# A change to a kernel

A Trainium2 kernel in raw Bass. Each change is traced through the code before it is run; then its result is given, and at the end why.

## The inputs

From the reference program:

~~~python
kernel_name = 'mk_sandwich_d2_jaxref_r8_f50fb9'
~~~

The reference program's inputs, by name, type and shape:

~~~text
L0_attn_hidden_states: float32 [4, 256, 512]
L0_attn_in_proj_w: float32 [512, 2048]
L0_attn_conv_w: float32 [1024, 4]
L0_attn_conv_b: float32 [1024]
L0_attn_x_proj_w: float32 [64, 1024]
L0_attn_dt_proj_w: float32 [1024, 32]
L0_attn_dt_bias: float32 [1024]
L0_attn_A_log: float32 [1024, 16]
L0_attn_D_param: float32 [1024]
L0_attn_out_proj_w: float32 [512, 1024]
L0_attn_dt_ln_w: float32 [32]
L0_attn_B_ln_w: float32 [16]
L0_attn_C_ln_w: float32 [16]
L0_ffn_W_base: float32 [512, 512]
L0_ffn_b_base: float32 [512]
L0_ffn_W_gate: float32 [8, 512]
L0_ffn_W_thr: float32 [512]
L0_ffn_b_thr: float32 [1]
L0_ffn_A_w: float32 [8, 16, 512]
L0_ffn_B_w: float32 [8, 512, 16]
L1_attn_norm_w: float32 [512]
L1_attn_in_proj_w: float32 [18560, 512]
L1_attn_conv_w: float32 [10240, 4]
L1_attn_conv_b: float32 [10240]
L1_attn_dt_bias: float32 [128]
L1_attn_A_log: float32 [128]
L1_attn_Dp: float32 [128]
L1_attn_gnorm_w: float32 [8192]
L1_attn_out_proj_w: float32 [512, 8192]
L1_ffn_w1: float32 [1792, 512]
L1_ffn_w1_scale: float32 [14, 4]
L1_ffn_w3: float32 [1792, 512]
L1_ffn_w3_scale: float32 [14, 4]
L1_ffn_w2: float32 [512, 1792]
L1_ffn_w2_scale: float32 [4, 14]
~~~

## The kernel

This version passes the check below. Parts that the changes do not touch are left out, as marked.

~~~python
from contextlib import ExitStack
import concourse.bass as bass
from concourse import mybir
F32 = mybir.dt.float32
F32R = mybir.dt.float32r
ALU = mybir.AluOpType
ACT = mybir.ActivationFunctionType
AX_X = mybir.AxisListType.X
P = 128
BATCH, SEQ, DM = 4, 256, 512
TOK = BATCH * SEQ
MT = TOK // P
KD = DM // P
HALF = 512
NH = TOK // HALF
BPH = HALF // SEQ
LN_EPS = 1e-5
DIN, NST, RNK, TAPS = 1024, 16, 32, 4
CD = DIN // P
NX = RNK + 2 * NST
# ... lines 21 to 24 left out
NHEAD, HP, NG, NS = 128, 64, 8, 128
# ... lines 26 to 33 left out
class Chain:
    def __init__(self, eng, sem, base=0):
        self.eng, self.sem, self.base, self.n = eng, sem, base, 0
# ... lines 37 to 40 left out
    def wait(self, n=None):
        self.eng.wait_ge(self.sem, self.base + (self.n if n is None else n))
# ... lines 43 to 49 left out
def build(nc, I, out):
    with ExitStack() as top:
        sems = {}
        def sem(name):
            if name not in sems:
                sems[name] = top.enter_context(nc.semaphore(name))
            return sems[name]
        def scope():
            return ExitStack()
        def sb(ctx, name, shape, dt=F32):
            return ctx.enter_context(nc.sbuf_tensor(name, shape, dt))
        def banks(ctx, name, n):
            return [ctx.enter_context(nc.psum_tensor(f"{name}{i}", [P, HALF], F32)) for i in range(n)]
        x_tok = I["x"].rearrange("(m p) d -> p m d", p=P)
        out_tok = out.rearrange("(m p) d -> p m d", p=P)
        bc_dram = nc.dram_tensor("bc_rows", [2 * NST, TOK], F32, kind="Internal").ap()
        acs_dram = nc.dram_tensor("acs_rows", [2, NHEAD, TOK], F32, kind="Internal").ap()
# ... lines 67 to 73 left out
        def norm_stage(tag, x, o, load_x, xT, rms, keep, quant=False):
            with scope() as c:
# ... lines 76 to 87 left out
                s_chain, s_var, s_sd, s_h = sem("norm_dve"), sem("norm_var"), sem("norm_sd"), sem("norm_h_ready")
# ... lines 89 to 97 left out
                with nc.Block() as block:
                    @block.sync
                    def _(sp):
# ... lines 101 to 108 left out
                        if xT is None:
                            for m in range(MT):
                                sp.wait_ge(s_h, m0 + m + 1)
# ... lines 112 to 114 left out
                    def _(dve):
                        ch = Chain(dve, s_chain, n0["chain"])
                        def normalise(src, dst, n, last=None):
                            for m in range(MT):
                                if n == 0 and load_x:
                                    dve.wait_ge(s_x, 16 * MT)
                                ch.mark(dve.bn_stats(st[:, m, :], src[:, m, :]))
# ... lines 122 to 127 left out
                            for m in range(MT):
                                i = dve.tensor_scalar(dst[:, m, :], src[:, m, :], mv[:, m, 0:1], rs[:, m:m + 1],
                                                      ALU.subtract, ALU.mult)
                                last(i) if last else ch.mark(i)
                            if not last:
                                ch.wait()
                        n = 0
                        if o is not None:
# ... lines 136 to 139 left out
                            for m in range(MT):
                                i = dve.tensor_tensor(x[:, m, :], x[:, m, :], o[:, m, :], ALU.add)
                                if xT is None:
                                    i.then_inc(s_h, 1)
# ... lines 144 to 152 left out
                        normalise(x, h, n, (lambda i: i.then_inc(s_h, 1)) if direct else None)
                        if rms:
                            for m in range(MT):
                                dve.tensor_tensor_reduce(sq[:], h[:, m, :], h[:, m, :], 1.0, 0.0, ALU.mult,
# ... lines 157 to 162 left out
                            for m in range(MT):
                                dve.tensor_scalar(h2[:, m, :], h[:, m, :], rs[:, m:m + 1], None,
                                                  ALU.mult).then_inc(s_h, 1)
                            dve.wait_ge(s_x, 16 * ((MT if load_x else 0) + 1))
                        if quant:
# ... lines 168 to 170 left out
                            ch.link(dve.tensor_scalar(fl(qs), fl(qa), 1.0 / FP8_MAX, Q_EPS, ALU.mult, ALU.add))
                            ch.link(dve.reciprocal(fl(qr), fl(qs)))
                            for m in range(MT):
                                for b in range(KD):
                                    i = dve.tensor_scalar(h[:, m, b * QB:(b + 1) * QB], h[:, m, b * QB:(b + 1) * QB],
                                                          qr[:, m, b:b + 1], qs[:, m, b:b + 1], ALU.mult, ALU.mult)
                                i.then_inc(s_h, 1)
                        norm_counts["chain"] += ch.n
                        for m in range(MT):
                            dve.wait_ge(s_hi, m0 + m + 1)
                            src = tb[m][:].rearrange("p (k t) -> p k t", k=KD)
                            hi = xT[0][:, :, m * P:(m + 1) * P]
                            lo = xT[1][:, :, m * P:(m + 1) * P]
                            if rms:
                                for k in range(KD):
                                    i = dve.scalar_tensor_tensor(
                                        out=lo[:, k, :], in0=src[:, k, :], scalar=nw[:, k:k + 1],
                                        in1=hi[:, k, :].bitcast(F32), op0=ALU.mult, op1=ALU.subtract)
                            else:
                                i = dve.tensor_tensor(lo, src, hi.bitcast(F32), ALU.subtract)
                            i.then_inc(s_lo, 1)
                    @block.scalar
                    def _(act):
# ... lines 194 to 203 left out
                        for m in range(MT):
                            act.wait_ge(s_t, m0 + m + 1)
                            src = tb[m][:].rearrange("p (k t) -> p k t", k=KD)
                            hi = xT[0][:, :, m * P:(m + 1) * P]
                            if rms:
                                for k in range(KD):
                                    i = act.activation(hi[:, k, :], src[:, k, :], ACT.Copy, scale=nw[:, k:k + 1])
                            else:
                                i = act.activation(hi, src, ACT.Copy)
                            i.then_inc(s_hi, 1)
                    @block.tensor
                    def _(pe):
                        if xT is None:
                            return
                        for m in range(MT):
                            pe.wait_ge(s_h, m0 + m + 1)
# ... lines 220 to 289 left out
def conv_half(dve, ch, cv, src, w, b):
    c3 = cv.rearrange("p (b t) -> p b t", t=SEQ)
    s3 = src.rearrange("p (b t) -> p b t", t=SEQ)
    ch.link(dve.tensor_scalar(cv, src, w[:, TAPS - 1:TAPS], b, ALU.mult, ALU.add))
    for s in range(1, TAPS):
        i = dve.scalar_tensor_tensor(out=c3[:, :, s:], in0=s3[:, :, :SEQ - s], scalar=w[:, TAPS - 1 - s:TAPS - s],
                                     in1=c3[:, :, s:], op0=ALU.mult, op1=ALU.add)
# ... lines 297 to 301 left out
def scan_in_proj(nc, sem, sb, banks, I, xT, xc, sz):
    with ExitStack() as c:
# ... lines 304 to 308 left out
        cv = [sb(c, f"ip_cv{i}", [P, HALF]) for i in range(NH)]
# ... lines 310 to 314 left out
        with nc.Block() as block:
# ... lines 316 to 324 left out
            def _(pool):
                pool.sem_inc(s_lo, 2)
                with pool.Fori(0, CD // 2) as i:
                    for q in range(2):
# ... lines 329 to 331 left out
                        pool.tensor_scalar(wh[q][:], ws[q][:], 1.0, 0.0, ALU.mult, ALU.add).then_inc(s_hi, 1)
# ... lines 333 to 336 left out
            def _(pe):
                pe.sem_inc(s_proj, 8)
                with pe.Fori(0, CD // 2) as i:
                    for q in range(2):
                        pe.wait_ge(s_lo, i * 2 + (q + 3))
                        for j in range(4):
                            pe.wait_ge(s_cv if j < 2 else s_sz, i * 4 + (2 * q + j % 2 + 1))
                            n0 = P * (j // 2)
                            t0 = HALF * (j % 2)
                            for k in range(KD):
                                last = mm3(pe, pb[4 * q + j][:],
                                           (wh[q][:, k, n0:n0 + P], wl[q][:, k, n0:n0 + P]),
                                           (xT[0][:, k, t0:t0 + HALF], xT[1][:, k, t0:t0 + HALF]),
                                           k == 0, k == KD - 1)
                            last.then_inc(s_proj, 1)
# ... lines 352 to 365 left out
            def _(act):
                act.sem_inc(s_sx, 2)
                act.sem_inc(s_sz, 4)
                with act.Fori(0, CD // 2) as i:
                    for q in range(2):
                        for j in range(2):
                            act.wait_ge(s_cv, i * 4 + (2 * q + j + 5))
                            act.wait_ge(s_tab, 32)
                            act.activation(xc[:, bass.ds(i * 2 + q, 1), j * HALF:(j + 1) * HALF],
                                           cv[j][:].unsqueeze(1), ACT.Silu).then_inc(s_sx, 1)
                        for j in range(2):
                            act.wait_ge(s_proj, i * 8 + (4 * q + j + 11))
                            act.wait_ge(s_tab, 32)
                            act.activation(sz[:, bass.ds(i * 2 + q, 1), j * HALF:(j + 1) * HALF],
                                           pb[4 * q + 2 + j][:].unsqueeze(1), ACT.Silu).then_inc(s_sz, 1)
def scan_params(nc, sem, sb, banks, I, xc, dt, cst, eps, bc_dram):
    with ExitStack() as c:
        R = RNK + 2 * NST
# ... lines 384 to 394 left out
        pq = banks(c, "sp_pq", 2)
        pd = banks(c, "sp_pd", 4)
        s_in, s_pp, s_cp, s_sq, s_ss = sem("sp_in"), sem("sp_proj"), sem("sp_copied"), sem("sp_sq"), sem("sp_sums")
        s_sd, s_rs, s_bcn, s_out = sem("sp_sd"), sem("sp_rs"), sem("sp_normed"), sem("sp_bc_out")
        s_pd, s_act, s_ln, s_dt = sem("sp_dtproj"), sem("sp_act"), sem("sp_ln"), sem("sp_dt")
        with nc.Block() as block:
            @block.sync
            def _(sp):
                for t, n in ((xp, "x_proj"), (dp, "dt_proj"), (db, "dt_bias0"), (lw, "ln_w0")):
                    sp.dma_start(t[:], I[n]).then_inc(s_in, 16)
                sp.wait_ge(s_bcn, 2)
                sp.dma_start(bc_dram, bcn[RNK:R, :]).then_inc(s_out, 16)
                sp.wait_ge(s_out, 16)
            @block.tensor
            def _(pe):
                pe.wait_ge(s_in, 64)
                for h in range(NH):
                    for k in range(CD):
                        i = pe.matmul(pp[h][0:R, :], xp[:, k, :], xc[:, k, h * HALF:(h + 1) * HALF],
                                      start=k == 0, stop=k == CD - 1)
                    i.then_inc(s_pp, 1)
                for h in range(NH):
                    pe.wait_ge(s_sq, h + 1)
                    pe.matmul(pq[h][0:R, :], cst[0:R, C_BLK:C_BLK + R], sq[:, h * HALF:(h + 1) * HALF],
                              start=True, stop=True).then_inc(s_ss, 1)
                pe.wait_ge(s_bcn, 2)
                for k in range(CD):
                    for h in range(NH):
                        n = 2 * k + h
                        if n >= 4:
                            pe.wait_ge(s_act, 2 * (n - 3))
                        pe.matmul(pd[n % 4][:], dp[:, k * P:(k + 1) * P], bcn[0:RNK, h * HALF:(h + 1) * HALF],
                                  start=True, stop=True).then_inc(s_pd, 1)
            @block.vector
            def _(dve):
                for h in range(NH):
                    dve.wait_ge(s_pp, h + 1)
                    dve.tensor_copy(p0[:, h * HALF:(h + 1) * HALF], pp[h][0:R, :]).then_inc(s_cp, 1)
                for h in range(NH):
                    t = slice(h * HALF, (h + 1) * HALF)
                    dve.wait_ge(s_sd, h + 1)
                    dve.reciprocal(rs[:, t], sd[:, t]).then_inc(s_rs, 1)
                    dve.wait_ge(s_rs, h + 1)
                    dve.scalar_tensor_tensor(out=bcn[:, t], in0=p0[:, t], scalar=lw[:, 0:1], in1=rs[:, t],
                                             op0=ALU.mult, op1=ALU.mult).then_inc(s_bcn, 1)
                for k in range(CD):
                    dve.wait_ge(s_ln, k + 1)
                    dve.tensor_tensor(dt[:, k, :], dt[:, k, :], rl[:, k, :], ALU.add).then_inc(s_dt, 1)
                dve.wait_ge(s_dt, CD)
            @block.scalar
            def _(act):
                for h in range(NH):
                    t = slice(h * HALF, (h + 1) * HALF)
                    act.wait_ge(s_cp, h + 1)
                    act.activation(sq[:, t], p0[:, t], ACT.Square).then_inc(s_sq, 1)
                act.wait_ge(s_in, 64)
                for h in range(NH):
                    t = slice(h * HALF, (h + 1) * HALF)
                    act.wait_ge(s_ss, h + 1)
                    act.activation(sd[:, t], pq[h][0:R, :], ACT.Sqrt, bias=eps[0:R, 1:2],
                                   scale=cst[0:R, C_INV:C_INV + 1]).then_inc(s_sd, 1)
                for k in range(CD):
                    for h in range(NH):
                        t = slice(h * HALF, (h + 1) * HALF)
                        n = 2 * k + h
                        act.wait_ge(s_pd, n + 1)
                        act.activation(dt[:, k, t], pd[n % 4][:], ACT.Abs, bias=db[:, k:k + 1]).then_inc(s_act, 1)
                        act.activation(rl[:, k, t], pd[n % 4][:], ACT.Relu, bias=db[:, k:k + 1]).then_inc(s_act, 1)
                act.wait_ge(s_act, 4 * CD)
                for k in range(CD):
                    act.activation(dt[:, k, :], dt[:, k, :], ACT.Exp, scale=-1.0).then_inc(s_act, 1)
                for k in range(CD):
                    act.wait_ge(s_act, 4 * CD + k + 1)
                    act.activation(dt[:, k, :], dt[:, k, :], ACT.Ln, bias=eps[:, 3:4]).then_inc(s_ln, 1)
def selective_scan(nc, sem, sb, banks, I, xc, dt, ident, bc_dram):
    RA = 4
    with ExitStack() as c:
        bcb = sb(c, "ss_bc", [P, 2 * NST, HALF])
        al = sb(c, "ss_al", [P, CD, NST])
        na = sb(c, "ss_na", [P, CD, NST])
# ... lines 475 to 480 stand in the diff
        u, = banks(c, "ss_u", 1)
        yb, = banks(c, "ss_y", 1)
        s_in = sem("ss_in")
        s_bc = [sem(f"ss_bc_in{i}") for i in range(NST // 4)]
# ... lines 485 to 492 stand in the diff
        def tiles(eng, body):
            with eng.Fori(0, CD - 1) as k:
                body(k, False)
            body(CD - 1, True)
        with nc.Block() as block:
            @block.sync
            def _(sp):
                sp.dma_start(al[:], I["a_log0"]).then_inc(s_in, 16)
                sp.dma_start(dd[:], I["d_0"]).then_inc(s_in, 16)
# ... lines 502 to 508 stand in the diff
                            src = bc_dram[r:r + BR, half * HALF:(half + 1) * HALF]
                            sp.dma_start(bcb[:, r:r + BR, :], src.partition_broadcast(P)).then_inc(s_bc[r0 // BR], 16)
            @block.scalar
            def _(act):
                act.wait_ge(s_in, 32)
                act.activation(al[:], al[:], ACT.Exp).then_inc(s_a, 1)
                act.wait_ge(s_a, 1)
                act.activation(na[:], al[:], ACT.Copy, scale=-1.0).then_inc(s_a, 1)
                act.wait_ge(s_a, 2)
                act.wait_ge(s_z, RA)
                for half in range(NH):
                    t = slice(half * HALF, (half + 1) * HALF)
                    def decay(k, n):
                        act.wait_ge(s_h, k * NST + (half * UH + n + 1))
                        act.wait_ge(s_a, 2)
                        src = dt[:, bass.ds(k, 1), t].rearrange("p a (b t) -> p (a b) t", t=SEQ)
                        act.activation(da[n % RA][:].rearrange("p (b t) -> p b t", t=SEQ)[:, :, 1:],
# ... lines 526 to 544 stand in the diff
                act.wait_ge(s_fin, NH * CD)
            @block.vector
            def _(dve):
                dve.sem_inc(s_h, RA)
                for i in range(RA):
                    dve.memset(da[i][:].rearrange("p (b t) -> p b t", t=SEQ)[:, :, 0:1], 0.0).then_inc(s_z, 1)
                dve.wait_ge(s_in, 32)
# ... lines 552 to 581 stand in the diff
            def _(pool):
                pool.sem_inc(s_pr, RA)
                for half in range(NH):
# ... lines 585 to 590 stand in the diff
                            pool.tensor_tensor(pr[n % 2][:], hh[n % RA][:], bcb[:, NST + n, :], ALU.mult
                                               ).then_inc(s_pr, 1)
            @block.tensor
            def _(pe):
                pe.sem_inc(s_y, 2)
                for half in range(NH):
                    t = slice(half * HALF, (half + 1) * HALF)
                    with pe.Fori(0, CD) as k:
                        base = k * NST + half * UH
                        pe.wait_ge(s_dg, k + (half * CD + 1))
                        pe.matmul(yb[:], dg[:], xc[:, bass.ds(k, 1), t].rearrange("p a t -> p (a t)"),
                                  start=True, stop=False).then_inc(s_y, 1)
                        for n in range(NST):
                            pe.wait_ge(s_pr, base + (RA + n + 1))
                            pe.matmul(yb[:], ident, pr[n % 2][:], start=False, stop=n == NST - 1
                                      ).then_inc(s_y, 1)
def scan_out_proj(nc, sem, sb, banks, I, xc, sz, o):
    with ExitStack() as c:
        wo = sb(c, "op_w", [P, CD, DM])
        wh = sb(c, "op_wh", [P, CD, DM], F32R)
        wl = sb(c, "op_wl", [P, CD, DM], F32R)
        yh = [sb(c, f"op_yh{i}", [P, TOK], F32R) for i in range(CD)]
        yl = [sb(c, f"op_yl{i}", [P, TOK], F32R) for i in range(2)]
        ob = banks(c, "op_b", MT)
        s_w, s_o, s_c, s_y, s_hi, s_lo, s_wh, s_wl = (sem("op_w_in"), sem("op_mm"), sem("op_copied"), sem("op_y"),
                                                      sem("op_hi"), sem("op_lo"), sem("op_w_hi"), sem("op_w_lo"))
        with nc.Block() as block:
            @block.sync
            def _(sp):
                for k in range(CD):
                    sp.dma_start(wo[:, k, :], I["w_out0"][:, k, :]).then_inc(s_w, 16)
            @block.gpsimd
            def _(pool):
                pool.wait_ge(s_w, 16 * CD)
                for k in range(CD):
                    pool.wait_ge(s_wh, k + 1)
                    pool.tensor_tensor(wl[:, k, :], wo[:, k, :], wh[:, k, :].bitcast(F32), ALU.subtract
                                       ).then_inc(s_wl, 1)
            @block.tensor
            def _(pe):
                for k in range(CD):
                    pe.wait_ge(s_lo, k + 1)
                    pe.wait_ge(s_wl, k + 1)
                    for m in range(MT):
                        r = slice(m * P, (m + 1) * P)
                        i = mm3(pe, ob[m][:], (yh[k][:, r], yl[k % 2][:, r]), (wh[:, k, :], wl[:, k, :]),
                                k == 0, k == CD - 1)
                        if k == CD - 1 or m == MT - 1:
                            i.then_inc(s_o, 1)
            @block.scalar
            def _(act):
                for k in range(CD):
                    if k == 0:
                        act.wait_ge(s_w, 16 * CD)
                    act.activation(wh[:, k, :], wo[:, k, :], ACT.Copy).then_inc(s_wh, 1)
                    act.wait_ge(s_y, k + 1)
                    act.activation(yh[k][:], xc[:, k, :], ACT.Copy).then_inc(s_hi, 1)
                for m in range(MT):
                    act.wait_ge(s_o, CD + m)
                    act.activation(o[:, m, :], ob[m][:], ACT.Copy).then_inc(s_c, 1)
                act.wait_ge(s_c, MT)
            @block.vector
            def _(dve):
                def gated(k):
                    dve.tensor_tensor(xc[:, k, :], xc[:, k, :], sz[:, k, :], ALU.mult).then_inc(s_y, 1)
                gated(0)
                for k in range(CD):
                    if k + 1 < CD:
                        gated(k + 1)
                    dve.wait_ge(s_hi, k + 1)
                    dve.wait_ge(s_y, k + 1)
                    if k >= 2:
                        dve.wait_ge(s_o, k - 1)
                    dve.tensor_tensor(yl[k % 2][:], xc[:, k, :], yh[k][:].bitcast(F32), ALU.subtract
                                      ).then_inc(s_lo, 1)
def experts(nc, sem, sb, banks, I, xT, o, ident):
    with ExitStack() as c:
        N2 = NE * ER + GW
        N = DM + N2
        ws = sb(c, "ex_ws", [P, KD, N])
# ... lines 671 to 688 left out
        def last(a):
            return a[:].unsqueeze(2)
        with nc.Block() as block:
# ... lines 692 to 700 left out
            def _(act):
                act.wait_ge(s_w, 16)
                for k in range(KD):
                    act.activation(wh[:, k, :], ws[:, k, :], ACT.Copy).then_inc(s_hi, 1)
# ... lines 705 to 708 left out
                for m in range(MT):
                    act.wait_ge(s_t, m + 1)
                    act.activation(hT[:, m * P:(m + 1) * P], pb[m % 4][:, 0:P], ACT.Copy).then_inc(s_hT, 1)
            @block.tensor
            def _(pe):
# ... lines 714 to 722 left out
                def base(m, stop):
# ... lines 724 to 727 left out
                for m in range(4):
                    base(m, False)
# ... lines 730 to 736 left out
                for m in range(MT):
                    if m >= 4:
                        pe.wait_ge(s_o, m - 3)
                        base(m, False)
# ... lines 741 to 744 left out
            def _(dve):
# ... lines 746 to 757 left out
                dve.tensor_tensor(e[:], g, last(mx).to_broadcast(bc), ALU.subtract).then_inc(s_d, 1)
                dve.wait_ge(s_e, 2)
                ch.link(dve.tensor_reduce(sm[:], e[:], AX_X, ALU.add))
                ch.mark(dve.tensor_scalar(th[:], th[:], MAX_THR, None, ALU.mult))
                ch.link(dve.reciprocal(sm[:], sm[:]))
                ch.link(dve.tensor_tensor(e[:], e[:], last(sm).to_broadcast(bc), ALU.mult))
                ch.link(dve.tensor_tensor(e[:], e[:], last(th).to_broadcast(bc), ALU.subtract))
# ... lines 765 to 769 left out
                ch.link(dve.tensor_tensor(e[:], e[:], last(sm).to_broadcast(bc), ALU.mult))
                for m in range(MT):
                    hv = hg[:, m, 0:NE * ER].rearrange("p (e r) -> p e r", r=ER)
                    ev = e[:, m, :].unsqueeze(2).to_broadcast([P, NE, ER])
                    dve.scalar_tensor_tensor(out=hv, in0=hv, scalar=MOE_SCALE, in1=ev, op0=ALU.mult,
                                             op1=ALU.mult).then_inc(s_hw, 1)
# ... lines 776 to 786 left out
def mixer_steps(nc, sem, sb, banks, I, xT, cst, eps, acs_dram, nacs, dtT):
    ident = cst[:, C_ID:C_ID + P]
    with ExitStack() as c:
# ... lines 790 to 798 left out
        da = sb(c, "st_da", [P, TOK])
# ... lines 800 to 810 left out
        with nc.Block() as block:
# ... lines 812 to 826 left out
            def _(pe):
                pe.wait_ge(s_lo, 1)
                for h in range(NH):
                    t = slice(h * HALF, (h + 1) * HALF)
# ... lines 831 to 834 left out
                for src, s_ready, dst in ((dt, s_dt, pt), (acs, s_acs, pa)):
                    pe.wait_ge(s_ready, 1)
                    for m in range(MT):
                        i = pe.transpose(dst[m // 4][:, (m % 4) * P:(m % 4 + 1) * P], src[:, m * P:(m + 1) * P], ident)
# ... lines 839 to 841 left out
            def _(act):
                act.wait_ge(s_in, 48)
                act.activation(wh[:], ws[:], ACT.Copy).then_inc(s_hi, 1)
                for h in range(NH):
                    t = slice(h * HALF, (h + 1) * HALF)
# ... lines 847 to 853 left out
                act.activation(na[:], al[:], ACT.Copy, scale=-1.0).then_inc(s_act, 1)
                act.activation(ab[:], ab[:], ACT.Ln, bias=eps[:, 3:4]).then_inc(s_act, 1)
                for h in range(2):
                    act.wait_ge(s_t, 3 + h)
                    act.activation(nacs[:, 4 * h:4 * h + 4, :], pa[h][:].rearrange("p (m t) -> p m t", t=P),
                                   ACT.Copy, scale=-1.0).then_inc(s_end, 1)
                act.wait_ge(s_end, 2)
            @block.vector
            def _(dve):
# ... lines 863 to 869 left out
                ch.link(dve.tensor_scalar(da[:], dt[:], na[:, 0:1], None, ALU.mult))
                dve.wait_ge(s_go, 2)
                dve.tensor_tensor_scan(acs[:], go[:], da[:], 0.0, ALU.mult, ALU.add).then_inc(s_acs, 1)
# ... lines 873 to 879 left out
def mixer_groups(nc, sem, sb, banks, I, xT, acc, cst, eps, acs_dram, nacs, dtT):
# ... lines 881 to 884 left out
    with ExitStack() as c:
# ... lines 886 to 902 left out
        rows = [sb(c, f"mg_rows{i}", [2, 2, HALF], F32R) for i in range(NH)]
# ... lines 904 to 917 left out
        py = banks(c, "mg_py", 2)
# ... lines 919 to 935 left out
        with nc.Block() as block:
            @block.sync
            def _(sp):
# ... lines 939 to 946 left out
                with sp.Fori(0, NG) as g:
                    w0 = g * PS + 1
                    for q in range(PAIRS):
                        p = g * PAIRS + q
                        def load_rows(h):
                            sp.wait_ge(s_seg, p * U + 4 * (h + 1))
                            src = acs_dram[:, bass.ds(p * 2, 2), h * HALF:(h + 1) * HALF]
                            sp.dma_start(rows[h][:].bitcast(F32), src).then_inc(s_row[h], 16)
# ... lines 955 to 962 left out
            def _(pool):
                pool.sem_inc(s_lo, 3)
                pool.sem_inc(s_sqt, 1)
                def split(q, w, n_proj):
# ... lines 967 to 969 left out
                    pool.tensor_scalar(wh[q][:], ws[:], 1.0, 0.0, ALU.mult, ALU.add).then_inc(s_hi, 1)
# ... lines 971 to 975 left out
                with pool.Fori(0, NG) as g:
# ... lines 977 to 980 left out
                    for q in range(PAIRS):
# ... lines 982 to 987 left out
                        pool.tensor_tensor(sq[:], yv, yv, ALU.mult).then_inc(s_sqt, 1)
# ... lines 989 to 992 left out
            def _(pe):
# ... lines 994 to 1000 left out
                def proj(q, j, ks):
                    t0 = HALF * (j % 2)
                    n0 = P * (j // 2)
                    for k in ks:
                        i = mm3(pe, pb[j][:], (wh[q][:, k, n0:n0 + P], wl[q][:, k, n0:n0 + P]),
                                (xT[0][:, k, t0:t0 + HALF], xT[1][:, k, t0:t0 + HALF]), k == 0, k == KD - 1)
# ... lines 1007 to 1011 left out
                with pe.Fori(0, NG) as g:
# ... lines 1013 to 1028 left out
                    with pe.Fori(0, PAIRS // 2) as qq:
                        for par in range(2):
                            q = qq * 2 + par
                            p = g * PAIRS + q
                            def y_mm(u):
                                b, hh = u // 2, u % 2
# ... lines 1035 to 1041 left out
                                r = slice(hh * HP, (hh + 1) * HP)
# ... lines 1043 to 1067 left out
                            for u in range(U):
                                b, hh = u // 2, u % 2
# ... lines 1070 to 1074 left out
                                r0 = (b % 2) * SEQ
                                rv = rows[u // 4][:, hh, r0:r0 + SEQ]
# ... lines 1077 to 1089 left out
                                elif u != 6:
# ... lines 1091 to 1111 left out
            def _(dve):
# ... lines 1113 to 1121 left out
                def tap(s, n, j, dst, w):
# ... lines 1123 to 1126 left out
                    d3 = dst[:, (j % 2) * HALF:(j % 2 + 1) * HALF].rearrange("p (b t) -> p b t", t=SEQ)[:, :, s:]
                    s3 = pb[j][:].rearrange("p (b t) -> p b t", t=SEQ)[:, :, :SEQ - s]
                    i = dve.scalar_tensor_tensor(out=d3, in0=s3, scalar=w[:, TAPS - 1 - s:TAPS - s], in1=d3,
                                                 op0=ALU.mult, op1=ALU.add)
# ... lines 1131 to 1138 left out
                with dve.Fori(0, NG) as g:
# ... lines 1140 to 1147 left out
                    with dve.Fori(0, PAIRS // 2) as qq:
                        for par in range(2):
# ... lines 1150 to 1153 left out
                            def skip(h):
                                t = slice(h * HALF, (h + 1) * HALF)
                                dve.wait_ge(s_y, p * U + (4 * h + 6))
                                dve.scalar_tensor_tensor(out=hT[par][:, t], in0=hT[par][:, t],
                                                         scalar=dp[:, bass.ds(p, 1)], in1=py[h][:], op0=ALU.mult,
                                                         op1=ALU.add).then_inc(s_y1, 1)
                            def gated(h):
                                t = slice(h * HALF, (h + 1) * HALF)
# ... lines 1162 to 1164 left out
                                dve.tensor_tensor(yb[:, bass.ds(q, 1), t].rearrange("p a t -> p (a t)"),
                                                  hT[par][:, t], sg[:, t], ALU.mult).then_inc(s_y2, 1)
                            for h in range(2):
# ... lines 1168 to 1170 left out
                                src = tb[:].rearrange("p (m a c) -> p m a c", a=2, c=HP)
                                dtv = dtT[:, 4 * h:4 * h + 4, bass.ds(p * 2, 2)].unsqueeze(3).to_broadcast(
                                    [P, 4, 2, HP])
                                dve.tensor_tensor(dst, src, dtv, ALU.mult).then_inc(s_hc, 1)
                            for u in range(U):
                                dve.wait_ge(s_e, (p * U + u) * 2 + 4)
                                dve.wait_ge(s_y, p * U + (u + 1))
                                dve.tensor_tensor(mm[u % 2][:], ee[u % 2][:], cbt[:, u // 2, :], ALU.mult
# ... lines 1179 to 1189 left out
                                if u == 6:
                                    gated(0)
                                    dve.wait_ge(s_wog, p + 1)
                                    dve.scalar_tensor_tensor(out=wogl[:, bass.ds(q, 1), :], in0=wos[:].unsqueeze(1),
                                                             scalar=gn[:, bass.ds(p, 1)],
                                                             in1=wogh[:, bass.ds(q, 1), :].bitcast(F32),
                                                             op0=ALU.mult, op1=ALU.subtract).then_inc(s_wgl, 1)
# ... lines 1197 to 1203 left out
                    def add(m):
                        dve.wait_ge(s_out, g * MT + (MT + m + 1))
                        dve.scalar_tensor_tensor(out=acc[:, m, :], in0=obs[m % 4][:], scalar=rs[:, m:m + 1],
                                                 in1=acc[:, m, :], op0=ALU.mult, op1=ALU.add).then_inc(s_acc, 1)
# ... lines 1208 to 1226 left out
            def _(act):
                act.sem_inc(s_e, 2)
                act.wait_ge(s_tab, 96)
                def first_tap(n_proj, j, dst, w, b):
                    act.wait_ge(s_proj, n_proj)
                    act.sem_inc(s_agate, 1)
                    act.activation(dst[:, (j % 2) * HALF:(j % 2 + 1) * HALF], pb[j][:], ACT.Identity, bias=b,
                                   scale=w[:, TAPS - 1:TAPS]).then_inc(s_tap, 1)
                def silu(n_cv, j, dst):
                    act.wait_ge(s_cv, n_cv)
                    t = slice((j % 2) * HALF, (j % 2 + 1) * HALF)
# ... lines 1238 to 1246 left out
                with act.Fori(0, NG) as g:
# ... lines 1248 to 1253 left out
                    with act.Fori(0, PAIRS // 2) as qq:
                        for par in range(2):
                            q = qq * 2 + par
                            p = g * PAIRS + q
                            for u in range(U):
                                b, hh = u // 2, u % 2
# ... lines 1260 to 1263 left out
                                for a, jc in ((slice(0, 3, 2), 0), (slice(1, 2), 1)):
                                    act.activation(e3[:, a, :], g3[:, a, :], ACT.Exp,
                                                   bias=nacs[:, 2 * b + jc, bass.ds(p * 2 + hh, 1)]
# ... lines 1267 to 1271 left out
                                if u == 3:
# ... lines 1273 to 1275 left out
                                    act.activation(wogh[:, bass.ds(q, 1), :], wos[:].unsqueeze(1), ACT.Copy,
                                                   scale=gn[:, bass.ds(p, 1)]).then_inc(s_wog, 1)
                                if u == 5:
                                    for j in range(2, 4):
                                        act.wait_ge(s_proj, (w0 + q + 3) * 4 + (j + 1))
                                        act.wait_ge(s_y2, p * 2 + 3)
                                        act.activation(sg[:, (j - 2) * HALF:(j - 1) * HALF], pb[j][:], ACT.Silu
# ... lines 1283 to 1285 left out
                    def high(m):
                        act.wait_ge(s_y2, g * 16 + (18 if m < 4 else 19))
                        act.wait_ge(s_out, g * MT + (m + 7))
                        act.activation(yh[m % 2][:], yb[:, :, m * P:(m + 1) * P], ACT.Copy).then_inc(s_yh, 1)
# ... lines 1290 to 1302 left out
def ffn(nc, sem, sb, banks, I, xT, o, ident):
    with ExitStack() as c:
        CW = 2 * QB
# ... lines 1306 to 1318 left out
        hh = [sb(c, f"ff_hh{i}", [P, CW], F32R) for i in range(2)]
# ... lines 1320 to 1324 left out
        s_gu, s_g, s_h0, s_h, s_ch = sem("ff_gu"), sem("ff_silu"), sem("ff_h0"), sem("ff_h_ready"), sem("ff_dve")
# ... lines 1326 to 1334 left out
        with nc.Block() as block:
# ... lines 1336 to 1348 left out
            def _(pool):
                pool.sem_inc(s_lo, 2)
                def body(f, par):
# ... lines 1352 to 1356 left out
                    pool.tensor_scalar(fl(wh[par]), fl(ws), 1.0, 0.0, ALU.mult, ALU.add).then_inc(s_hi, 1)
                    pool.tensor_scalar(f2(w2h[par]), f2(w2s), 1.0, 0.0, ALU.mult, ALU.add).then_inc(s_hi, 1)
# ... lines 1359 to 1364 left out
            def _(pe):
                pe.sem_inc(s_o, MT + 1)
                def body(f, par):
                    base = f * MT
                    def turn(m):
                        pe.wait_ge(s_h, base + (m + 1))
                        pe.wait_ge(s_hl, base + (m + 1))
# ... lines 1372 to 1375 left out
                    def down(m):
                        pe.wait_ge(s_hl, base + (m + 3))
                        pe.wait_ge(s_acc, base + (m + 1))
                        for b in range(2):
                            r = slice(b * QB, (b + 1) * QB)
                            i = mm3(pe, po[m % 2][:], (hh[m % 2][:, r], hl[m % 2][:, r]),
# ... lines 1382 to 1384 left out
                    for m in range(MT):
                        pe.wait_ge(s_h0, base + (m + 1))
# ... lines 1387 to 1401 left out
            def _(act):
                def body(f, par):
                    base = f * MT
                    def hi(m):
                        act.wait_ge(s_t, base + (m + 1))
                        act.wait_ge(s_o, base + (m + MT))
                        act.activation(hh[m % 2][:], pt[m % 2][:, 0:CW], ACT.Copy).then_inc(s_hh, 1)
                    for m in range(MT):
                        act.wait_ge(s_gu, base + (m + 1))
                        act.wait_ge(s_h0, base + (m + 1))
# ... lines 1412 to 1417 left out
            def _(dve):
# ... lines 1419 to 1424 left out
                def dequantise(f, part):
# ... lines 1426 to 1432 left out
                    dve.tensor_tensor(wv, wv, scv.unsqueeze(2).to_broadcast([P, 2 * KD, QB]), ALU.mult
# ... lines 1434 to 1436 left out
                def body(f, par, last=False):
                    base = f * MT
                    ch = Chain(dve, s_ch, f * (MT * LINKS))
                    def lo(m):
                        dve.wait_ge(s_hh, base + (m + 1))
                        dve.tensor_tensor(hl[m % 2][:], pt[m % 2][:, 0:CW], hh[m % 2][:].bitcast(F32), ALU.subtract
                                          ).then_inc(s_hl, 1)
                    def add(m):
                        dve.wait_ge(s_o, base + (m + MT + 2))
                        dve.tensor_tensor(o[:, m, :], o[:, m, :], po[m % 2][:], ALU.add).then_inc(s_acc, 1)
                    for m in range(MT):
                        i = m % 2
                        dve.wait_ge(s_g, base + (m + 1))
                        dve.wait_ge(s_t, base + m) if m else None
                        hv = h[i][:].rearrange("p (b n) -> p b n", n=QB)
                        dve.tensor_tensor(h[i][:], g[i][:], pg[i][:, CW:2 * CW], ALU.mult).then_inc(s_h0, 1)
                        dve.wait_ge(s_h0, base + (m + 3))
                        ch.link(dve.tensor_reduce(qa[i][:], hv, AX_X, ALU.max, apply_absolute_value=True))
                        ch.link(dve.tensor_scalar(qs[i][:], qa[i][:], 1.0 / FP8_MAX, Q_EPS, ALU.mult, ALU.add))
                        ch.link(dve.reciprocal(qr[i][:], qs[i][:]))
                        ch.link(dve.tensor_tensor(hv, hv, qr[i][:].unsqueeze(2).to_broadcast([P, 2, QB]), ALU.mult))
                        dve.tensor_tensor(hv, hv, qs[i][:].unsqueeze(2).to_broadcast([P, 2, QB]), ALU.mult
                                          ).then_inc(s_h, 1)
# ... lines 1460 to 1463 left out
                        if 1 <= m <= 3 and not last:
# ... lines 1465 to 1473 left out
def laid_out(a):
# ... lines 1475 to 1486 left out
    edges = (0, RNK, RNK + NST, RNK + 2 * NST)
# ... lines 1488 to 1521 left out
    return {
# ... lines 1523 to 1531 left out
        "a_log0": f("L0_attn_A_log").reshape(CD, P, NST).transpose(1, 0, 2),
# ... lines 1533 to 1553 left out
def kernel(**inputs):
# ... lines 1555 to 1559 left out
    for name, a in laid_out(inputs).items():
# ... lines 1561 to 1567 left out
~~~

## The check

Each version is built for the chip and then run in the instruction-level simulator with its race detector on. The run must end, and the outputs must be finite and agree with the reference within bounds. A version can fail by a data race, a semaphore race, a deadlock, NaN or inf, wrong values, a read of memory that it has not written, or a refusal by the build. The simulator fills memory that was never written with NaN and refuses most reads of bytes that still belong to an earlier tile.

## Change 1, to the kernel above

~~~diff
--- before.py
+++ after.py
@@ -475,6 +475,8 @@
         dd = sb(c, "ss_d", [P, CD])
         dg = sb(c, "ss_dg", [P, P])
         dbx = [sb(c, f"ss_dbx{i}", [P, HALF]) for i in range(2)]
+        us = sb(c, "ss_us", [P, HALF])
+        dbp = [sb(c, f"ss_dbp{i}", [P, HALF]) for i in range(2)]
         hh = [sb(c, f"ss_h{i}", [P, HALF]) for i in range(RA)]
         pr = [sb(c, f"ss_pr{i}", [P, HALF]) for i in range(2)]
         da = banks(c, "ss_da", RA)
@@ -485,8 +487,15 @@
         s_a, s_z, s_da, s_u, s_dbx, s_h = (sem("ss_a"), sem("ss_zero"), sem("ss_decay"), sem("ss_u_ready"),
                                            sem("ss_dbx_ready"), sem("ss_h_ready"))
         s_pr, s_y, s_dg, s_fin = sem("ss_prod"), sem("ss_summed"), sem("ss_diag"), sem("ss_done")
+        s_us, s_dbp = sem("ss_u_copied"), sem("ss_dbx_by_pool")
         UH = CD * NST
         BR = 4
+        NV = NST // BR * (BR - 1)
+        NP = NST // BR
+        def by_pool(n):
+            return n % BR == BR - 1
+        def v_count(n):
+            return n // BR * (BR - 1) + n % BR
         def rows_landed(eng, half, n):
             if n % BR == 0:
                 eng.wait_ge(s_bc[n // BR], 32 * (half + 1))
@@ -502,7 +511,8 @@
                 for half in range(NH):
                     for r0 in range(0, NST, BR):
                         if half:
-                            sp.wait_ge(s_dbx, UH - NST + r0 + BR)
+                            sp.wait_ge(s_dbx, CD * NV - NV + v_count(r0 + BR))
+                            sp.wait_ge(s_dbp, CD * NP - NP + (r0 + BR) // BR)
                         for r in (r0, NST + r0):
                             if half and r >= NST:
                                 sp.wait_ge(s_pr, RA + UH - NST + r0 + BR)
@@ -526,19 +536,27 @@
                                        src[:, :, 1:], ACT.Exp,
                                        scale=na[:, bass.ds(k, 1), n:n + 1].rearrange("p a n -> p (a n)")
                                        ).then_inc(s_da, 1)
+                    def copied(k):
+                        act.wait_ge(s_u, k + (half * CD + 1))
+                        if half or not isinstance(k, int):
+                            act.wait_ge(s_dbp, k * NP + half * CD * NP)
+                        act.activation(us[:], u[:], ACT.Copy).then_inc(s_us, 1)
                     def diag(k):
                         act.activation(dg[:], ident, ACT.Copy, scale=dd[:, bass.ds(k, 1)]).then_inc(s_dg, 1)
                     def body(k, last):
                         for n in range(RA, NST):
                             decay(k, n)
                         if not last:
-                            for n in range(RA):
+                            for n in range(RA - 1):
                                 decay(k + 1, n)
+                            copied(k + 1)
+                            decay(k + 1, RA - 1)
                         act.wait_ge(s_y, (k + half * CD) * (NST + 1) + (2 + NST + 1))
                         act.activation(xc[:, bass.ds(k, 1), t], yb[:].unsqueeze(1), ACT.Copy).then_inc(s_fin, 1)
                         if not last:
                             diag(k + 1)
                     diag(0)
+                    copied(0)
                     for n in range(RA):
                         decay(0, n)
                     tiles(act, body)
@@ -552,30 +570,38 @@
                 for half in range(NH):
                     t = slice(half * HALF, (half + 1) * HALF)
                     def inputs(k, n):
-                        dve.wait_ge(s_h, (k * NST) + (half * UH + n + RA - 1))
+                        dve.wait_ge(s_h, (k * NST) + (half * UH + n + RA - (1 if n else 0)))
                         rows_landed(dve, half, n)
                         dve.tensor_tensor(dbx[n % 2][:], u[:], bcb[:, n, :], ALU.mult).then_inc(s_dbx, 1)
                     def dt_x(k):
                         flat = lambda a: a[:, bass.ds(k, 1), t].rearrange("p a t -> p (a t)")
-                        dve.wait_ge(s_dbx, k * NST + half * UH) if half or not isinstance(k, int) else None
+                        if half or not isinstance(k, int):
+                            dve.wait_ge(s_dbx, k * NV + half * CD * NV)
+                            dve.wait_ge(s_us, k + half * CD)
                         dve.tensor_tensor(u[:], flat(dt), flat(xc), ALU.mult).then_inc(s_u, 1)
                     def body(k, last):
                         base = k * NST + half * UH
                         for n in range(NST):
                             if n + 1 < NST:
-                                inputs(k, n + 1)
-                            elif not last:
-                                dve.wait_ge(s_u, k + (half * CD + 2))
-                                inputs(k + 1, 0)
-                            dve.wait_ge(s_dbx, base + (n + 1))
+                                if not by_pool(n + 1):
+                                    inputs(k, n + 1)
+                            if by_pool(n):
+                                dve.wait_ge(s_dbp, k * NP + (half * CD * NP + (n + 1) // BR))
+                                src = dbp[n // BR % 2]
+                            else:
+                                dve.wait_ge(s_dbx, k * NV + (half * CD * NV + v_count(n) + 1))
+                                src = dbx[n % 2]
                             dve.wait_ge(s_da, base + (n + 1))
                             dve.wait_ge(s_pr, base + (n + 1))
-                            dve.tensor_tensor_scan(hh[n % RA][:], da[n % RA][:], dbx[n % 2][:], 0.0,
+                            dve.tensor_tensor_scan(hh[n % RA][:], da[n % RA][:], src[:], 0.0,
                                                    ALU.mult, ALU.add).then_inc(s_h, 1)
                             if n == NST - 2 and not last:
                                 dt_x(k + 1)
+                            if n == NST - 1 and not last:
+                                dve.wait_ge(s_us, k + (half * CD + 2))
+                                inputs(k + 1, 0)
                     dt_x(0)
-                    dve.wait_ge(s_u, half * CD + 1)
+                    dve.wait_ge(s_us, half * CD + 1)
                     inputs(0, 0)
                     tiles(dve, body)
             @block.gpsimd
@@ -585,6 +611,14 @@
                     with pool.Fori(0, CD) as k:
                         base = k * NST + half * UH
                         for n in range(NST):
+                            if n % BR == 0:
+                                m = n + BR - 1
+                                if n == 0:
+                                    pool.wait_ge(s_us, k + (half * CD + 1))
+                                pool.wait_ge(s_h, base + (RA + m - 2 * BR + 1) if m >= 2 * BR else base + RA)
+                                rows_landed(pool, half, m - m % BR)
+                                pool.tensor_tensor(dbp[m // BR % 2][:], us[:], bcb[:, m, :], ALU.mult
+                                                   ).then_inc(s_dbp, 1)
                             pool.wait_ge(s_h, base + (RA + n + 1))
                             rows_landed(pool, half, n)
                             pool.wait_ge(s_y, k * (NST + 1) + (half * CD * (NST + 1) + n + (1 if n < 2 else 2)))
~~~

### Trace

1. The diff, hunk by hunk.
- Buffers: adds `us` [128,512] and `dbp[0..1]`, all F32 in SBUF.
- Names: adds `s_us` and `s_dbp`, NV=12, NP=4, `by_pool` (n=3,7,11,15) and `v_count`.
- `sync`: the half-1 reload waits on `s_dbx` with new counts, and on `s_dbp`.
- `scalar`: adds `copied(k)`, which copies PSUM `u` to `us`, placed before `decay(k + 1, RA - 1)` and after `diag(0)`.
- `vector`: `inputs` runs only for non-pool n; `dt_x` waits on `s_us`; the scan takes `dbp` or `dbx`; `inputs(k + 1, 0)` moves behind scan 15.
- `gpsimd`: at n%4==0 it writes `dbp[m // BR % 2]` for m=n+3.

2. Operands and space. Pool's new product reads `us` and `bcb[:, m, :]` and writes `dbp`, all SBUF. The Trainium skill (PSUM) bars GpSimd from PSUM; `u` is a bank, so the copy through ScalarE is what makes the operand legal. Shapes are [128,512] throughout and all start at partition 0. Growth is 3 × 2 KiB = 6 KiB per partition. Outer allocations are left out, so a total cannot be formed. The banks stay at 4 + 1 + 1 = 6.

3. Who writes `u`, `us` and `dbp` before the first read? `dt_x(0)` writes `u` and raises `s_u` to 1. `copied(0)` waits `s_u` ≥ 1, writes `us` and raises `s_us` to 1. Pool at n=0, k=0 waits `s_us` ≥ 1, `s_h` ≥ 4 (met by `dve.sem_inc(s_h, RA)`) and `s_bc[0]` ≥ 32, then writes `dbp[0]` for m=3. Scan 3 waits `s_dbp` ≥ 0 + (3+1)//4 = 1. Each first read follows its write.

4. Counting `s_dbx`. Per k the DVE products are n=0,1,2,4,5,6,8,9,10,12,13,14, twelve in number. Scan 4 waits `v_count(4) + 1` = 4, the fourth product. Scan 14 waits 3*3+2+1 = 12. For k=7, half 1, scan 14 waits 84 + 96 + 12 = 192, the last one. `s_dbp`: scan 15 waits 4 per k, and 28 + 32 + 4 = 64 at the end. The counts agree.

5. Reuse of `dbx[n % 2]`. Are slots overwritten early, now that the sequence is 0,1,0,0,1,0,...? `inputs(k, n)` for n>0 waits `s_h` ≥ base+n+3, which with the initial 4 means scans 0..n-2 are finished. n=2 overwrites scan 0's slot and waits base+5: scan 0 done. n=4 overwrites scan 2's slot and waits base+7: scans 0..2 done. n=1 waits base+4: everything of the previous k done. n=0 waits base+4 and overwrites scan 14's slot. No self-block either: `inputs(k, 4)` is issued at n=3, after scan 2 has been issued. `inputs(k + 1, 0)` is issued after scan 15, which it needs. Closed.

6. Reuse of `dbp`. m=11 shares slot 0 with m=3 and waits base+4+11-8+1 = base+8, meaning scans 0..3 done. m=15 waits base+12, meaning scans 0..7 done. m=3 and m=7 wait base+4: all of the previous k's scans done, 11 and 15 included. Across halves base is 128, so `s_h` ≥ 132 means all 128 scans of half 0. Ordered.

7. Reuse of `u` and `us`. `dt_x(k + 1)` overwrites `u` after scan 14 and waits `s_dbx` ≥ (k+1)*12 (DVE's twelve reads) and `s_us` ≥ k+1 (ScalarE's read). Half 1's `dt_x(0)` waits 96 and 8. `copied(k + 1)` overwrites `us` only with `s_dbp` ≥ (k+1)*4, all four Pool reads. Only `copied(0)` of half 0 skips it, where no reader exists. Both are closed by those waits.

8. Could ScalarE and VectorE meet in `u`'s bank? The Trainium skill says any two of TensorE, ScalarE and VectorE in one bank and quadrant raise an error, reads against reads included. ScalarE touches `u` only in `copied`, after `s_u`. VectorE's next touch is `inputs(k + 1, 0)` behind `s_us` ≥ k+2 (or `half * CD + 1` at the start), and later products follow in its queue. Scan 15, between them, reads `da[3]` and `dbp[1]`. No meeting.

9. Reload of `bcb` for half 1. At r0=0 sync waits `s_dbx` ≥ 96-12+3 = 87 (k=7, n=0..2) and `s_dbp` ≥ 32-4+1 = 29 (k=7, m=3): all four rows read. At r0=12 the figures are 96 and 32. Upper rows keep the `s_pr` wait. Readers in half 1 wait 64 on the block: DVE at n=0,4,8,12, which are never pool rows, and Pool through `rows_landed(pool, half, m - m % BR)`.

10. A cycle? The chain at a k boundary: scan 14 (k), then `dt_x(k+1)`, needing `s_us` of k, already met. Then scan 15 needs `dbp` m=15, which Pool issues at n=12 after product 11, which needs scan 11; its `s_h` wait needs scan 7. ScalarE's decays 0..2 of k+1 need scans 12..14; `copied(k + 1)` needs `dt_x(k+1)` and m=15; `decay(k + 1, 3)` needs scan 15, which does not need the copy. DVE then waits `s_us`, which the copy gives. Pool reaches the next k after product 15 and waits the same copy. PE's `diag(k)` was issued in the previous body, so product 11's `s_y` wait is met without passing the copy. A middle trip, n=7: m=7 is issued at Pool's n=4 after product 3; scan 7 needs product 3 and m=7. No cycle.

11. The half boundary. ScalarE finishes the last `xc` copy, runs `diag(0)`, then `copied(0)` waits `s_u` ≥ 9 and `s_dbp` ≥ 32. DVE's `dt_x(0)` needs only 96 and 8, and sync needs only half-0 counts. All are reachable.

12. Semaphore ownership: `s_us` is raised only by ScalarE, `s_dbp` only by Pool, `s_dbx` only by DVE, each by completion increments in its queue. No wait can be met by a different engine's increment. Same-engine overwrites of `us` and `dbp` are behind reader waits that imply the earlier write.

13. Weighing: the arithmetic per product is unchanged, so values should match. The riskiest new access is ScalarE's read of bank `u` beside VectorE's use of it, closed by `dve.wait_ge(s_us, k + (half * CD + 2))`; next is `dbp` reuse, closed by the `s_h` wait. The remaining doubt is the 6 KiB against unprinted allocations. The forecast is a pass.

Verdict before the run: it passes the check (chance of passing: 89 in 100).

### Result

The version passed the check. It also gave the right result on a Trainium2 chip.

## Why change 1 passed

A near version failed with a data race:

~~~text
PsumBankConflict: PSUM bank conflict (core 0): DVE READ(ss_u0) and the earlier Activation READ(ss_u0) both use PSUM bank 4, partitions 0-31, and nothing orders them: the earlier instruction is Activation instruction #97 and engine DVE is only synchronized with Activation instructions through #93.
Prior Instruction I-907 : ACT Activation wait:S[ss_u_ready]>=1 out=[dt.float32@ss_us_set:[[512, 128], [1, 512]]] in=[dt.float32@ss_u0_set:[[512, 128], [1, 512]], 0, 1, 0] func=ActivationFunctionType.Copy  update:S[ss_u_copied]++1
[cut]
~~~

From that version to this one:

~~~diff
--- before.py
+++ after.py
@@ -548,7 +548,8 @@
                             decay(k, n)
                         if not last:
-                            for n in range(RA):
+                            for n in range(RA - 1):
                                 decay(k + 1, n)
                             copied(k + 1)
+                            decay(k + 1, RA - 1)
                         act.wait_ge(s_y, (k + half * CD) * (NST + 1) + (2 + NST + 1))
                         act.activation(xc[:, bass.ds(k, 1), t], yb[:].unsqueeze(1), ACT.Copy).then_inc(s_fin, 1)
@@ -570,5 +571,5 @@
                     t = slice(half * HALF, (half + 1) * HALF)
                     def inputs(k, n):
-                        dve.wait_ge(s_h, (k * NST) + (half * UH + n + RA - 1))
+                        dve.wait_ge(s_h, (k * NST) + (half * UH + n + RA - (1 if n else 0)))
                         rows_landed(dve, half, n)
                         dve.tensor_tensor(dbx[n % 2][:], u[:], bcb[:, n, :], ALU.mult).then_inc(s_dbx, 1)
@@ -585,7 +586,4 @@
                                 if not by_pool(n + 1):
                                     inputs(k, n + 1)
-                            elif not last:
-                                dve.wait_ge(s_u, k + (half * CD + 2))
-                                inputs(k + 1, 0)
                             if by_pool(n):
                                 dve.wait_ge(s_dbp, k * NP + (half * CD * NP + (n + 1) // BR))
@@ -600,6 +598,9 @@
                             if n == NST - 2 and not last:
                                 dt_x(k + 1)
+                            if n == NST - 1 and not last:
+                                dve.wait_ge(s_us, k + (half * CD + 2))
+                                inputs(k + 1, 0)
                     dt_x(0)
-                    dve.wait_ge(s_u, half * CD + 1)
+                    dve.wait_ge(s_us, half * CD + 1)
                     inputs(0, 0)
                     tiles(dve, body)
~~~

The place most easily broken is PSUM bank `u`, read both by ScalarE in `copied` and by VectorE in `inputs`. The rule, stated by the Trainium skill's PSUM page and enforced in the message, is that two of these engines may not touch one bank × quadrant at once, reads against reads included.

Two lines keep it: `dve.wait_ge(s_us, half * CD + 1)` before `inputs(0, 0)`, and `dve.wait_ge(s_us, k + (half * CD + 2))` before `inputs(k + 1, 0)`. Later products follow in the DVE queue. Before the next write, `dt_x` waits `s_us` again.

The near version waited on `s_u` at both places. That orders DVE behind its own write of `u`, not behind the copy. Its message names an Activation Copy from `ss_u0` with `wait:S[ss_u_ready]>=1`, so `copied(0)` of the first half, against a DVE read of `ss_u0`, synchronized only through Activation #93, not #97. The DVE instruction is cut off; likely it is the product in `inputs(0, 0)`.

A later pair, `inputs(k + 1, 1)` against `copied(k + 1)`, had the same gap by the code; no run shows it. `inputs(k + 1, 0)` did not: there it stood before scan 15, and `decay(k + 1, RA - 1)` waited for scan 15 ahead of the copy. Moving that product behind scan 15 lets scan 15 proceed without the copy. The kernel before the change had no `copied`, so ScalarE never read `u`.

The trace in hindsight. Step 8 decided it: it cited the read-against-read rule and found both `s_us` waits. The counts in steps 4 to 7 and 9 recount correctly: 192 and 64 at the end, 87 and 29 at the first reload.

One false detail, in step 10: "PE's `diag(k)` was issued in the previous body". `diag` is ScalarE's activation, and `diag(0)` stands before `tiles`, in no body. PE only waits on `s_dg`. The conclusion survives, since `diag(k)` still precedes the body of k.

Step 2 left the space total open because of left-out allocations; the accepted build settles that the 6 KiB fit. The simulator run and the chip's right result agree with the deadlock analysis of steps 10 and 11.

To carry over. When a change makes a second engine read a PSUM bank, check that the first engine's next access, even a read, is ordered behind that read's completion (here by a wait on its own semaphore), and not only behind the write that both engines read.
